# A change to a kernel

A Trainium2 kernel in raw Bass. Each change is traced through the code before it is run; then its result is given, and at the end why.

## The inputs

From the reference program:

~~~python
kernel_name = 'mk_vit_tower_cls_d1_tok_img256_r4_f965d7'
~~~

The reference program's inputs, by name, type and shape:

~~~text
x: float32 [32, 64, 64, 3]
cls_tok: float32 [1, 1, 64]
L0_tok_fc0_w: float32 [3, 32]
L0_tok_fc0_b: float32 [32]
L0_tok_sw0: float32 [32, 32, 20, 20]
L0_tok_cw0: float32 [32, 32]
L0_tok_cb0: float32 [32]
L0_tok_sw1: float32 [32, 32, 20, 20]
L0_tok_cw1: float32 [32, 32]
L0_tok_cb1: float32 [32]
L0_tok_sw2: float32 [32, 32, 20, 20]
L0_tok_cw2: float32 [32, 32]
L0_tok_cb2: float32 [32]
L0_tok_sw3: float32 [32, 32, 20, 20]
L0_tok_cw3: float32 [32, 32]
L0_tok_cb3: float32 [32]
L0_tok_fc1_w: float32 [32, 64]
L0_tok_fc1_b: float32 [64]
L0_tok_fc2_w: float32 [64, 1]
L0_tok_fc2_b: float32 [1]
L0_attn_w_qkv: float32 [64, 192]
L0_attn_b_qkv: float32 [192]
L0_attn_w_proj: float32 [64, 64]
L0_attn_b_proj: float32 [64]
L0_ffn_gate_w: float32 [64, 64]
L0_ffn_lattice_weights: float32 [64, 64, 64]
L0_ffn_out_w: float32 [64, 64]
L0_ffn_out_b: float32 [64]
L0_ffn_ln_g: float32 [64]
L0_ffn_ln_b: float32 [64]
~~~

## The kernel

This version passes the check below. Parts that the changes do not touch are left out, as marked.

~~~python
from contextlib import ExitStack
import concourse.bass as bass
from concourse import mybir
NIMG, GRID, CH, MODES, LAYERS = 32, 64, 32, 20, 4
FC = 64
RI = 2
B4 = 4
NG = 4
GIMG = B4 * NG
PASSES = NIMG // GIMG
PIX = GRID * GRID
BANK = 512
# ... lines 13 to 15 left out
KOUT = RI * MODES
Q = 32
# ... lines 18 to 25 left out
LAST = MODES - B4
# ... lines 27 to 32 left out
TOK = GRID + 1
HEADS, HD = 8, 8
EXPERTS, TOPK = 64, 6
RADIUS = 32
EPS = 1e-5
NT = NIMG * TOK
BC = 4
NC = NIMG // BC
CT = BC * TOK
NZ = 5
ZT = NT // NZ
VH = HD + 1
LW = EXPERTS + 2
SENTINEL = -3.0e38
LB = 8
LK = NIMG // LB
PAIRS = EXPERTS // 2
PROJECT_AT = [(k + 2) * PAIRS + 8 + 2 * i for k in range(LK - 1) for i in range(LB // BC)]
ADD_AT = [n + 2 for n in PROJECT_AT]
CENTRE_AT = [(k + 2) * PAIRS + 14 for k in range(LK - 1)]
FINISH_AT = [(k + 2) * PAIRS + 20 for k in range(LK - 1)]
ZR = 6
LN_STEP = 13
SELECTED = EXPERTS // 8
LAG = 3
TAIL_LOADS = 13
# ... lines 59 to 62 left out
AX = mybir.AxisListType
class Count:
    def __init__(self, sem, per_turn, unit=1, credit=0):
        self.sem, self.stride, self.unit, self.credit = sem, per_turn * unit, unit, credit
# ... lines 67 to 75 left out
def vit_kernel(nc, coords_w, coords_c, expand0, fc0_t, tables, spec_w, fc1_w, fc1_b, fc2_w, fc2_b,
# ... lines 77 to 80 left out
    with ctx:
        def sb(name, shape, dt=F32):
            return ctx.enter_context(nc.sbuf_tensor(name, shape, dt))
        def sem(name):
            return ctx.enter_context(nc.semaphore(name))
        X = sb("X", [128, NG, B4, 4, 4, GRID])
# ... lines 87 to 90 left out
        MIXED = sb("MIXED", [128, MIXB * 128])
# ... lines 92 to 103 left out
        DW = sb("DW", [128, 2, 2 * Q])
        EW = sb("EW", [128, 3 * GRID])
        ident = sb("ident", [128, 128])
        TABLES = sb("TABLES", [128, LAYERS, TABLE])
        E0 = sb("E0", [128, OCT, 128])
        F0 = sb("F0", [CH, OCT, Q])
        W0 = sb("W0", [128, OCT, CH])
        W1 = sb("W1", [128, FC])
# ... lines 112 to 118 stand in the diff
        HM = sb("HM", [GRID, HEADS])
        OUTSIDE = sb("OUTSIDE", [TOK, TOK])
        BAND4 = sb("BAND4", [TOK, 4 * TOK])
        T1 = work[:, 0:5120].rearrange("p (s a b) -> p s a b", s=2, a=KOUT)
        TR = work[:, 5120:10240].rearrange("p (r a b c) -> p r a b c", r=2, a=B4, b=MODES)
        PSALL = ctx.enter_context(nc.psum_tensor("PSALL", [128, 8, BANK], F32))
        PS = [PSALL[:, i, :] for i in range(8)]
# ... lines 126 to 128 left out
        NF = GIMG * FB // 2
        xp_ready, c_full = Count(sem("pixels_on_partitions"), GIMG), Count(sem("columns_full"), ROUNDS)
        z_ready = Count(sem("rows_on_partitions"), GIMG)
# ... lines 132 to 144 left out
        fc1_full, fc1_ready = Count(sem("fc1_full"), NF), Count(sem("fc1_ready"), NF)
        fc2_full, fc2_ready = Count(sem("fc2_full"), GIMG), Count(sem("fc2_ready"), GIMG)
        ho_out = Count(sem("hidden_stored"), NG, unit=128)
        arena = X[:].rearrange("p g b q c w -> p (g b q c w)")
        H = arena[0:TOK, 0:2048].rearrange("p (b d) -> p b d", b=NIMG)
        Y = arena[0:TOK, 2048:6144].rearrange("p (b t d) -> p b t d", b=NIMG, t=2)
        TMP = arena[0:TOK, 6144:8192].rearrange("p (b d) -> p b d", b=NIMG)
        YT = arena[:, 8192:8192 + NT]
        QTW = arena[:, 10272:10272 + NT + 128]
        QT = QTW[0:GRID, 0:NT]
        KT = arena[0:GRID, 12352:12352 + NT]
        V = T1[0:TOK, 0].rearrange("p a b -> p (a b)")[:, 0:NIMG * HEADS * VH].rearrange("p (b h e) -> p b h e", b=NIMG, h=HEADS)
        VZ = T1[:, 0].rearrange("p a b -> p (a b)")
        O = T1[0:TOK, 1].rearrange("p a b -> p (a b)")[:, 0:2048].rearrange("p (b d) -> p b d", b=NIMG)
        modes_mem = TR.rearrange("p r a b c -> p (r a b c)")
        KMZ = modes_mem[:, 0:2 * HEADS * CT].rearrange("p (r h t) -> p r h t", r=2, h=HEADS)
        KM = KMZ[0:GRID]
        sw_mem = SW[:].rearrange("p a b c -> p (a b c)")
        HT = HEADS * TOK
        PR = sw_mem[0:TOK, 0:4 * HT].rearrange("p (r h t) -> p r h t", r=4, h=HEADS)
        PTZ = sw_mem[:, 4 * HT:6 * HT].rearrange("p (r h t) -> p r h t", r=2, h=HEADS)
        PT = PTZ[0:TOK]
        NV = TMP
        OT = MIXED[0:GRID, 0:2 * CT].rearrange("p (r t) -> p r t", r=2)
        LG = arena[0:TOK, 12352:12352 + NIMG * LW].rearrange("p (b e) -> p b e", b=NIMG)
        LR = MIXED[0:TOK, 0:NIMG * LW].rearrange("p (b e) -> p b e", b=NIMG)
        SC = arena[0:TOK, 10272:10272 + NIMG * EXPERTS].rearrange("p (b e) -> p b e", b=NIMG)
        SC2 = T1[0:TOK].rearrange("p s a b -> p (s a b)")[:, 0:2 * NIMG * EXPERTS].rearrange("p (b t e) -> p b t e", b=NIMG, t=2)
        ZX = modes_mem[:, NT:NT + ZR * ZT].rearrange("p (r t) -> p r t", r=ZR)
        LT = modes_mem[:, 0:NT]
        SHM = sw_mem[:, 0:NT // 2].bitcast(BF16)
        SLOZ = sw_mem[:, NT // 2:NT].bitcast(BF16)
        SLO = SLOZ[0:EXPERTS]
        REST = sw_mem[:, 6 * HT + 2048:6 * HT + 2048 + NT]
        WE = spec_mem[:, 0:EXPERTS // 2 * GRID].rearrange("p (e d) -> p e d", d=GRID)
        SEL = sw_mem[:, 6 * HT:6 * HT + 2048].bitcast(BF16).rearrange("p (e n) -> p e n", n=128)
        SQ = T1[0:TOK].rearrange("p s a b -> p (s a b)")[:, 0:NIMG * GRID].rearrange("p (b d) -> p b d", b=NIMG)
        M8 = spec_mem[0:TOK, 2560:2560 + NIMG * 8].rearrange("p (b e) -> p b e", b=NIMG)
        smx = sb("smx", [TOK, NIMG, HEADS])
        emx = sb("emx", [TOK, NIMG, HEADS])
# ... lines 185 to 190 stand in the diff
        nv_full, nv_ready, em_ready, nw_ready = sem("outside_full"), sem("outside_ready"), sem("exp_max_ready"), sem("outside_weighed")
        ones_set = sem("ones_set")
        high_ready, rest_ready, mid_ready, lo_ready = sem("high_ready"), sem("rest_ready"), sem("middle_ready"), sem("low_ready")
        dve_step = sem("dve_step")
        var_ready, dev_ready = sem("variance_ready"), sem("deviation_ready")
        centred, squared, y_ready = sem("centred"), sem("squared"), sem("layernorm_ready")
        hb_ready, hl_ready, ob_ready = sem("residual_and_bias_ready"), sem("residual_and_shift_ready"), sem("output_bias_ready")
        sum_ready, mean_ready, square_sum_ready = sem("sums_ready"), sem("means_ready"), sem("square_sums_ready")
        inverse_ready, half_ready = sem("inverse_deviations_ready"), sem("first_half_normalized")
        chosen, weighed, ln_ready, scaled = sem("chosen"), sem("chosen_weighed"), sem("last_layernorm_ready"), sem("last_scaled")
        yt_full, yt_ready = sem("yt_full"), sem("yt_ready")
        q_full, q_ready = sem("q_full"), sem("q_ready")
        k_full, k_ready = sem("k_full"), sem("k_ready")
        v_full, v_ready = sem("v_full"), sem("v_ready")
        km_ready, s_full, s_ready = sem("masked_keys_ready"), sem("scores_full"), sem("scores_ready")
        max_ready, sub_ready, exp_ready = sem("max_ready"), sem("shifted_ready"), sem("exp_ready")
        pt_full, pt_ready = sem("pt_full"), sem("pt_ready")
        o_full, o_ready = sem("o_full"), sem("o_ready")
        ot_full, ot_ready = sem("ot_full"), sem("ot_ready")
        pj_full, pj_ready = sem("projected_full"), sem("projected_ready")
        lg_full, lg_ready = sem("logits_full"), sem("logits_ready")
        le_ready, lx_ready, sc_ready = sem("shifted_logits_ready"), sem("exp_logits_ready"), sem("expert_scores_ready")
        st_full, lo_copied = sem("st_full"), sem("low_rest_copied")
        bc_full, zx_ready, zx_used = sem("broadcast_full"), sem("zx_ready"), sem("zx_used")
        lt_full, lt_ready = sem("lt_full"), sem("lt_ready")
        f_full, f_ready = sem("ffn_full"), sem("ffn_ready")
        out_ready, last_ready, out_stored = sem("out_ready"), sem("last_chunk_ready"), sem("out_stored")
        SPR = [PSALL[:, 2 * i:2 * i + 2, 0:4 * TOK] for i in range(2)]
        PTP = PSALL[:, 4:6, 0:4 * TOK]
        def straight(eng, i):
            at = 64 * (i // 2) + RI * LAST
            eng.dma_start(MODE[0][at:at + RI * B4, i % 2].rearrange("p k o -> p (k o)"),
                          MIXED[NG * i:128:GIMG, LAST // B4 * MODES * CH:]).then_inc(straight_in.sem, 16)
        def tail_sync(sp):
            sp.dma_start(H[1:TOK, NIMG - B4:], hidden_tokens[:, NIMG - B4:]).then_inc(last_h_in, 16)
            sp.dma_start(WE, w_expert).then_inc(we_in, 16)
            for k in range(LK):
                a = slice(k * LB, (k + 1) * LB)
                if k < LK - 1:
                    sp.wait_ge(out_ready, k + 1)
                else:
                    sp.wait_ge(last_ready, 1)
                sp.dma_start(out.rearrange("b t d -> t b d")[:, a], TMP[:, a]).then_inc(out_stored, 16)
# ... lines 234 to 252 stand in the diff
                    b = c * BC + i
                    m = pe.matmul(PS[4][0:TOK, i * GRID:(i + 1) * GRID], YT[0:GRID, b * TOK:(b + 1) * TOK],
                                  WQKV[:, 2 * GRID:3 * GRID], start=True, stop=True)
                m.then_inc(v_full, 1)
            def outside_sums(c):
                pe.wait_ge(v_ready, c + 1)
                if c >= 2:
                    pe.wait_ge(nv_ready, c - 1)
                pe.matmul(PS[5 + c % 2][0:TOK, 0:BC * GRID].rearrange("p (b h e) -> p b h e", b=BC, h=HEADS), OUTSIDE[:],
                          V[:, c * BC:(c + 1) * BC, :, 0:HD], start=True, stop=True).then_inc(nv_full, 1)
            for c in range(NC + 2):
                if c < NC:
                    pe.wait_ge(y_ready, c * BC // LB + 1)
# ... lines 266 to 272 left out
            def scores(b):
                if b == 0:
                    pe.wait_ge(q_ready, NC)
                    pe.wait_ge(k_ready, NC)
                    pe.wait_ge(v_ready, NC)
                    pe.wait_ge(yt_ready, NC)
                    pe.wait_ge(nv_ready, NC)
                    pe.wait_ge(ones_set, 1)
                if b % BC == 0:
                    pe.wait_ge(km_ready, HEADS * (b // BC + 1))
# ... lines 283 to 289 stand in the diff
                for hf in range(2):
                    m = pe.matmul(SPR[b % 2][:, hf, :], QTW[:, b * TOK:b * TOK + 128],
                                  KMZ[:, b // BC % 2, 4 * hf:4 * hf + 4, b % BC * TOK:(b % BC + 1) * TOK],
                                  start=True, stop=True)
                m.then_inc(s_full, 1)
            def turn_probs(b):
# ... lines 296 to 298 left out
                for h in range(HEADS):
                    m = pe.transpose(PTP[0:TOK, h // 4, h % 4 * TOK:(h % 4 + 1) * TOK], PR[:, b % 4, h, :],
                                     ident[0:TOK, 0:TOK])
                m.then_inc(pt_full, 1)
            def values(b):
# ... lines 304 to 306 left out
                for h in range(HEADS):
                    at, v = (b % BC * HEADS + h) * VH, (b * HEADS + h) * VH
# ... lines 309 to 378 left out
            def output_projection(c):
# ... lines 380 to 388 left out
                m.then_inc(f_full, 1)
            for n in range(0, NZ * PAIRS + 4, 2):
                if n in PROJECT_AT:
                    output_projection(PROJECT_AT.index(n))
                if n < NZ * PAIRS:
                    broadcast(n)
                    broadcast(n + 1)
                if n >= 4:
                    expert_products(n - 4)
# ... lines 398 to 406 stand in the diff
                nc.scalar.copy(YT[0:rows, c * CT:(c + 1) * CT], PS[c % 2][0:rows, 0:CT]).then_inc(yt_ready, 1)
            def deviation(n, k):
# ... lines 409 to 420 stand in the diff
                nc.scalar.activation(QT[:, c * CT:(c + 1) * CT], PS[2][0:GRID, 0:CT], ACT.Identity, bias=BQK[:, 0:1]
                                     ).then_inc(q_ready, 1)
                act.wait_ge(k_full, c + 1)
                nc.scalar.activation(KT[:, c * CT:(c + 1) * CT], PS[3][0:GRID, 0:CT], ACT.Identity, bias=BQK[:, 1:2]
                                     ).then_inc(k_ready, 1)
                if c:
# ... lines 427 to 437 stand in the diff
                    if r == 0 and c:
                        act.wait_ge(s_full, c * BC)
                    mask_keys(c + 1, range(2 * r, 2 * r + 2))
                if 1 <= i <= NIMG:
                    b = i - 1
                    act.wait_ge(sub_ready, b + 1)
                    nc.scalar.activation(PR[:, b % 4], PR[:, b % 4], ACT.Exp).then_inc(exp_ready, 1)
                    if b % BC == BC - 1:
                        a = slice(b - BC + 1, b + 1)
                        nc.scalar.activation(emx[:, a], smx[:, a], ACT.Exp, scale=-1.0).then_inc(em_ready, 1)
                if i >= LAG and i - LAG < NIMG:
                    b = i - LAG
                    act.wait_ge(pt_full, b + 1)
# ... lines 451 to 483 left out
            for z in range(NZ):
                if z >= 2:
                    deviation(2, z - 2)
                act.wait_ge(zx_used, (z + 1) * PAIRS // 2)
                nc.scalar.copy(LT[:, z * ZT:(z + 1) * ZT], PS[4 + z % 2][:, 0:ZT]).then_inc(lt_ready, 1)
            deviation(2, LK - 1)
        def outside_sums_out(act, c):
            act.wait_ge(nv_full, c + 1)
            nc.scalar.copy(NV[:, c * BC:(c + 1) * BC, :], PS[5 + c % 2][0:TOK, 0:BC * GRID].rearrange("p (b d) -> p b d", b=BC)
                           ).then_inc(nv_ready, 1)
        def turn_out(act, c):
            act.wait_ge(ot_full, c + 1)
            nc.scalar.copy(OT[:, c % 2, :], PS[7][0:GRID, 0:CT]).then_inc(ot_ready, 1)
        def tail_pool(pool):
            pool.wait_ge(tail_w, 16 * TAIL_LOADS)
            def square(n, k):
# ... lines 500 to 508 stand in the diff
                nc.gpsimd.tensor_tensor(NV[:, a].rearrange("p b (h e) -> p (b h) e", h=HEADS),
                                        NV[:, a].rearrange("p b (h e) -> p (b h) e", h=HEADS),
                                        emx[:, a].rearrange("p b h -> p (b h)").unsqueeze(2).broadcast_to([TOK, BC * HEADS, HD]),
                                        ALU.mult).then_inc(nw_ready, 1)
            pool.wait_ge(nv_ready, NC)
            for i in range(LN_STEP + LK * LB):
                if i < NIMG:
                    pool.wait_ge(max_ready, i + 1)
                    nc.gpsimd.tensor_tensor(PR[:, i % 4], PR[:, i % 4],
                                            smx[:, i, :].unsqueeze(2).broadcast_to([TOK, HEADS, TOK]),
                                            ALU.subtract).then_inc(sub_ready, 1)
                if i < 2 * SELECTED:
                    r, e = 64 * (i // SELECTED), i % SELECTED * 8
                    pool.wait_ge(sub_ready, i + 1)
                    nc.gpsimd.tensor_copy(SEL[r:r + EXPERTS].rearrange("p a n -> p (a n)").rearrange("p (e n) -> p e n", e=EXPERTS)[:, e:e + 8],
# ... lines 524 to 529 stand in the diff
                    square(1, (i - LN_STEP - 3) // LB)
            for k in range(LK):
                a = slice(k * LB, (k + 1) * LB)
                pool.wait_ge(chosen, k + 1)
                pool.wait_ge(lx_ready, k + 1)
                nc.gpsimd.tensor_tensor(SC[:, a], SC[:, a], TMP[:, a], ALU.mult).then_inc(weighed, 1)
            pool.wait_ge(weighed, LK)
            nc.gpsimd.memset(SLOZ[EXPERTS:128], 0.0).then_inc(zeros_set, 1)
            pool.wait_ge(zeros_set, 1)
            for c in range(NC):
                t = slice(c * CT, (c + 1) * CT)
                pool.wait_ge(lo_copied, c + 1)
                nc.gpsimd.tensor_tensor(SLO[:, t], REST[0:EXPERTS, t], SLO[:, t], ALU.subtract).then_inc(lo_ready, 1)
# ... lines 543 to 555 left out
        def tail_vector(dve):
            steps = [0]
            def link(ins):
                steps[0] += 1
                ins.then_inc(dve_step, 1)
                dve.wait_ge(dve_step, steps[0])
            def over(x, n=LB):
                return x.unsqueeze(2).broadcast_to([TOK, n, GRID])
            def rows(x, n):
                return x.unsqueeze(1).broadcast_to([TOK, n, GRID])
            def centre(src, k):
                a = slice(k * LB, (k + 1) * LB)
# ... lines 568 to 732 stand in the diff
            def load_coords(p):
                sp.dma_start(COORDS.rearrange("p s h u c v -> p (s h u c v)"), coords_w[p]).then_inc(xw_in.sem, 16)
                sp.dma_start(XC[:].rearrange("p b c w -> p (b c w)"), coords_c[p]).then_inc(xc_in.sem, 16)
            load_coords(0)
            for dst, src in [(DW, dft_w), (TABLES, tables)]:
                sp.dma_start(dst[:], src).then_inc(first_consts, 16)
            for dst, src in [(E0, expand0), (F0, fc0_t), (EW, idft_w), (ident, ident_in),
                             (W1, fc1_w), (B1, fc1_b), (W2, fc2_w), (B2, fc2_b)]:
                sp.dma_start(dst[:], src).then_inc(consts, 16)
            sp.wait_ge(ring_zeroed, 1)
# ... lines 743 to 781 left out
            for p in range(PASSES):
                for l in range(LAYERS):
                    layer(p, l)
                    if l == LAYERS - 1 and p + 1 < PASSES:
                        turn.wait(ih_full, 6)
                        load_coords(p + 1)
                    turn.next()
# ... lines 789 to 794 stand in the diff
                            sp.dma_start(
                                hid_scr[p, n].rearrange("b (j q d n) -> q d j b n", j=2, q=2, d=4)[q, d],
                                HO[Q * d:Q * d + 2, :, 256 * q:256 * q + 256]).then_inc(ho_out.sem, 16)
                passes.next()
            sp.wait_ge(ho_out.sem, PASSES * NG * 128)
            tail_sync(sp)
        @block.tensor
        def _(pe):
            pe.sem_inc(piece_used.sem, piece_used.credit)
            pe.sem_inc(x_full.sem, x_full.credit)
# ... lines 805 to 831 left out
            def rows(l, k):
                r = k // 2
                cols.wait(z_ready, k + 1)
                if k % 2 == 0:
                    if r < 2:
                        turn.wait(g_ready, 0)
                    else:
                        turn.wait(sp_ready, r - 1)
                m = dft_rows(l, spec_bank[r % 2], k % 2 * SPW, Z[:, k % 4])
                if k % 2:
                    m.then_inc(sp_full.sem, 1)
# ... lines 843 to 1093 left out
        def _(dve):
# ... lines 1095 to 1130 left out
            def layer(l):
                if l:
                    for k in range(4):
                        pixels_onto_partitions(k)
                    for r in range(ROUNDS):
# ... lines 1136 to 1138 left out
                        for i in range(2):
                            rows_onto_partitions(Z[:, (2 * r + i) % 4], 0, i).then_inc(z_ready.sem, 1)
                        if 2 * r + 4 < GIMG:
                            pixels_onto_partitions(2 * r + 4)
                            pixels_onto_partitions(2 * r + 5)
                for n in range(NG):
# ... lines 1145 to 1150 stand in the diff
                layer(0)
                turn.next()
                for l in range(1, LAYERS):
                    layer(l)
                    turn.next()
                    cols.next()
                if p + 1 < PASSES:
                    first_rows_onto_partitions()
                for m in range(GIMG):
                    if m % 4 == 0 and m:
# ... lines 1161 to 1177 stand in the diff
            tail_pool(pool)
def row_of(layer, p, q, c):
    return 16 * p + 4 * q + c if layer % 2 else 4 * p + 16 * q + c
def constants():
    import numpy as np
    w = np.arange(GRID)
# ... lines 1184 to 1196 left out
    twice = np.where(k == 0, 1.0, 2.0)[:, None]
    idft_w = np.zeros((2, RI, Q, GRID))
    idft_w[:, 0, 0:MODES], idft_w[:, 1, 0:MODES] = twice * cos.T, -twice * sin.T
    rows = np.zeros((LAYERS, 128, KOUT + 4 * Q), f)
    for l in range(LAYERS):
        forward = [row_of(l, p, 2 * half + q, c) for half in range(2) for p in range(4) for q in range(2) for c in range(4)]
        forward = np.array(forward).reshape(2, Q)
        inverse = [row_of(l, 2 * half + p, q, 2 * t + c)
                   for half in range(2) for p in range(2) for t in range(SETS) for q in range(4) for c in range(2)]
        inverse = np.array(inverse).reshape(2, Q)
# ... lines 1207 to 1221 left out
    rows = d.pop("rows")
# ... lines 1223 to 1258 left out
    d["gate_w"], d["out_w"] = ffn["gate_w"].T, np.tile(ffn["out_w"].T, (2, 1))
    d["w_expert"] = ffn["lattice_weights"].reshape(EXPERTS // 2, 128, GRID).transpose(1, 0, 2)
    d["out_b"], d["ln_g"], d["ln_b"] = every(ffn["out_b"]), every(ffn["ln_g"]), every(ffn["ln_b"])
    d["cls_rows"] = np.tile(a["cls_tok"].reshape(1, 1, GRID), (1, NIMG, 1))
# ... lines 1263 to 1280 left out
~~~

## The check

Each version is built for the chip and then run in the instruction-level simulator with its race detector on. The run must end, and the outputs must be finite and agree with the reference within bounds. A version can fail by a data race, a semaphore race, a deadlock, NaN or inf, wrong values, a read of memory that it has not written, or a refusal by the build. The simulator fills memory that was never written with NaN and refuses most reads of bytes that still belong to an earlier tile. The race detector takes semaphore waits and drains, with what follows from them, as order. Queue order serves between TensorE's matmuls and transposes, except in the row-tile case below; on another engine it does not order a compute instruction's write after an earlier compute instruction's read, whatever the distance. It also counts as data races, when nothing orders them, two engines on one PSUM bank and 32-partition quadrant, reads included; two matmuls from different row tiles of one tiling mode into one bank and quadrant; and two Pool instructions in which different Q7 cores both read or both write the same 16 partitions, the cores being counted from each operand's start partition. A wait on an engine's compute instruction covers its earlier compute instructions. Most reads of SBUF or PSUM bytes last written under another tensor's name are refused, padding included.

## Change 1, to the kernel above

~~~diff
--- before.py
+++ after.py
@@ -112,7 +112,8 @@
         B1 = sb("B1", [128, 1])
         W2 = sb("W2", [128, CH])
         B2 = sb("B2", [128, 1])
-        WQKV, WP = sb("WQKV", [GRID, 3 * GRID]), sb("WP", [GRID, GRID])
+        WQKVZ, WP = sb("WQKV", [128, 3 * GRID]), sb("WP", [GRID, GRID])
+        WQKV = WQKVZ[0:GRID]
         BQK, BV, BP = sb("BQK", [GRID, 2]), sb("BV", [TOK, GRID]), sb("BP", [TOK, GRID])
         GATE, WO, OB = sb("GATE", [GRID, EXPERTS]), sb("WO", [128, GRID]), sb("OB", [TOK, GRID])
         LNG, LNB = sb("LNG", [TOK, GRID]), sb("LNB", [TOK, GRID])
@@ -185,6 +186,7 @@
         rden = sb("rden", [TOK, NIMG, HEADS])
         st = sb("st", [TOK, 4, NIMG])
         h_in, last_h_in, tail_w = sem("tokens_loaded"), sem("last_tokens_loaded"), sem("tail_weights_loaded")
+        middle_h_in, wide_zeroed, keys_clear = sem("middle_tokens_loaded"), sem("qkv_rows_zeroed"), sem("keys_place_clear")
         hidden_tokens = hid_scr.rearrange("p g b (h w) -> h (p g b) w", w=GRID)
         keys_zeroed, probs_zeroed = sem("lower_keys_zeroed"), sem("lower_probabilities_zeroed")
         we_in, sel_ready, zeros_set = sem("expert_weights_loaded"), sem("selector_ready"), sem("low_zeros_set")
@@ -234,19 +236,20 @@
             sp.wait_ge(out_stored, 16 * LK)
         def tail_tensor(pe):
             pe.wait_ge(tail_w, 16 * TAIL_LOADS)
+            pe.wait_ge(wide_zeroed, 1)
             def transposes(c, src, width, dst, full):
                 for i in range(BC):
                     m = pe.transpose(dst[0:width, i * TOK:(i + 1) * TOK], src(c * BC + i), ident[0:TOK, 0:TOK])
                 m.then_inc(full, 1)
             def qkv(c):
                 pe.wait_ge(yt_ready, c + 1)
-                x = YT[0:GRID, c * CT:(c + 1) * CT]
+                x = YT[:, c * CT:(c + 1) * CT]
                 if c:
                     pe.wait_ge(q_ready, c)
-                pe.matmul(PS[2][0:GRID, 0:CT], WQKV[:, 0:GRID], x, start=True, stop=True).then_inc(q_full, 1)
+                pe.matmul(PS[2][:, 0:CT], WQKVZ[:, 0:2 * GRID], x, start=True, stop=True).then_inc(q_full, 1)
                 if c:
                     pe.wait_ge(k_ready, c)
-                pe.matmul(PS[3][0:GRID, 0:CT], WQKV[:, GRID:2 * GRID], x, start=True, stop=True).then_inc(k_full, 1)
+                pe.matmul(PS[3][:, 0:CT], WQKVZ[:, GRID:3 * GRID], x, start=True, stop=True).then_inc(k_full, 1)
                 if c:
                     pe.wait_ge(v_ready, c)
                 for i in range(BC):
@@ -283,7 +286,7 @@
                 if b == 0:
                     pe.wait_ge(keys_zeroed, 1)
                     pe.wait_ge(probs_zeroed, 1)
-                    for i in range(10):
+                    for i in range(4):
                         pe.matmul(SPR[0][:, 0, :], ident[:], KMZ[:, 0, 0:4, 0:TOK], start=True, stop=True)
                 if b >= 2:
                     pe.wait_ge(s_ready, b - 1)
@@ -398,9 +401,6 @@
             for c in range(len(PROJECT_AT), NC):
                 output_projection(c)
         def tail_scalar(act):
-            act.wait_ge(ho_out.sem, (PASSES * NG - 1) * ho_out.stride // NG)
-            act.dma_start(H[0:1], cls_rows).then_inc(h_in, 16)
-            act.dma_start(H[1:TOK, 0:NIMG - B4], hidden_tokens[:, 0:NIMG - B4]).then_inc(h_in, 16)
             act.wait_ge(tail_w, 16 * TAIL_LOADS)
             def feature_rows(c, rows, done):
                 act.wait_ge(yt_full, done + c + 1)
@@ -409,12 +409,20 @@
                 a = slice(k * LB, (k + 1) * LB)
                 act.wait_ge(var_ready, n * LK + k + 1)
                 nc.scalar.activation(st[:, 2, a], st[:, 1, a], ACT.Sqrt).then_inc(dev_ready, 1)
-            deviation(0, 0)
-            deviation(0, 1)
+            def mask_keys(c, heads):
+                for h in heads:
+                    nc.scalar.activation(KM[:, c % 2, h, :], KT[:, c * CT:(c + 1) * CT], ACT.Copy,
+                                         scale=HM[:, h:h + 1]).then_inc(km_ready, 1)
+            for k in range(LK - 1):
+                deviation(0, k)
             feature_rows(0, GRID, 0)
-            for k in range(2, LK):
-                deviation(0, k)
             for c in range(NC):
+                if c == 3:
+                    deviation(0, LK - 1)
+                    act.wait_ge(keys_clear, 1)
+                    act.wait_ge(k_ready, 1)
+                if c >= 4:
+                    mask_keys(0, range(2 * (c - 4), 2 * (c - 3)))
                 if c + 1 < NC:
                     feature_rows(c + 1, GRID, 0)
                 act.wait_ge(q_full, c + 1)
@@ -427,11 +435,6 @@
                     outside_sums_out(act, c - 1)
             outside_sums_out(act, NC - 1)
             act.wait_ge(k_ready, NC)
-            def mask_keys(c, heads):
-                for h in heads:
-                    nc.scalar.activation(KM[:, c % 2, h, :], KT[:, c * CT:(c + 1) * CT], ACT.Copy,
-                                         scale=HM[:, h:h + 1]).then_inc(km_ready, 1)
-            mask_keys(0, range(HEADS))
             for i in range(LN_STEP + LK * LB):
                 if i < NIMG - BC:
                     c, r = i // BC, i % BC
@@ -500,9 +503,19 @@
                 a = slice(k * LB, (k + 1) * LB)
                 pool.wait_ge(centred, n * LK + k + 1)
                 nc.gpsimd.tensor_tensor(Y[:, a, 1, :] if n < 2 else SQ[:, a], TMP[:, a], TMP[:, a], ALU.mult).then_inc(squared, 1)
-            for k in range(LK):
+            for k in range(LK - 1):
                 square(0, k)
-            nc.gpsimd.tensor_tensor(H, H, BP[:].unsqueeze(1).broadcast_to([TOK, NIMG, GRID]), ALU.add).then_inc(hb_ready, 1)
+            pool.wait_ge(squared, LK - 1)
+            pool.wait_ge(ho_out.sem, PASSES * ho_out.stride)
+            pool.sem_inc(keys_clear, 1)
+            nc.gpsimd.memset(KMZ[GRID:128], 0.0).then_inc(keys_zeroed, 1)
+            pool.wait_ge(keys_zeroed, 1)
+            nc.gpsimd.memset(PTZ[GRID:128], 0.0).then_inc(probs_zeroed, 1)
+            pool.wait_ge(probs_zeroed, 1)
+            square(0, LK - 1)
+            def residual_and_bias(k):
+                a = slice(k * LB, (k + 1) * LB)
+                nc.gpsimd.tensor_tensor(H[:, a], H[:, a], BP[:].unsqueeze(1).broadcast_to([TOK, LB, GRID]), ALU.add).then_inc(hb_ready, 1)
             def weigh_outside(c):
                 a = slice(c * BC, (c + 1) * BC)
                 pool.wait_ge(em_ready, c + 1)
@@ -524,6 +537,8 @@
                                           ident[r:r + EXPERTS, r + e:r + e + 8].unsqueeze(2).broadcast_to([EXPERTS, 8, GRID])
                                           ).then_inc(sel_ready, 1)
                     pool.wait_ge(sel_ready, i + 1)
+                if i < NIMG and i % LB == 5:
+                    residual_and_bias(i // LB)
                 if BC <= i <= NIMG and i % BC == min(1, NIMG - i):
                     weigh_outside(i // BC - 1)
                 if i > LN_STEP and (i - LN_STEP - 3) % LB == 0:
@@ -568,165 +583,181 @@
                 link(nc.vector.reduce_sum(st[:, 0, a], src[:, a], AX.X))
                 link(nc.vector.tensor_scalar(st[:, 0, a], st[:, 0, a], 1.0 / GRID, None, ALU.mult))
                 nc.vector.tensor_tensor(TMP[:, a], src[:, a], over(st[:, 0, a]), ALU.subtract).then_inc(centred, 1)
-            def deviations(squares, n, k):
+            def variances(squares, n, k):
                 a = slice(k * LB, (k + 1) * LB)
                 dve.wait_ge(squared, n * LK + k + 1)
                 link(nc.vector.reduce_sum(st[:, 1, a], squares[:, a], AX.X))
                 nc.vector.tensor_scalar(st[:, 1, a], st[:, 1, a], 1.0 / GRID, EPS, ALU.mult, ALU.add).then_inc(var_ready, 1)
+            def deviations(n, k):
+                a = slice(k * LB, (k + 1) * LB)
                 dve.wait_ge(dev_ready, n * LK + k + 1)
                 link(nc.vector.reciprocal(st[:, 3, a], st[:, 2, a]))
                 return a
-            dve.wait_ge(tail_w, 16 * TAIL_LOADS)
-            dve.wait_ge(h_in, 32)
-            for k in range(LK + 1):
-                if k == LK - 1:
-                    dve.wait_ge(last_h_in, 16)
-                if k < LK:
-                    centre(H, k)
-                if k:
-                    a = deviations(Y[:, :, 1, :], 0, k - 1)
-                    nc.vector.tensor_tensor(Y[:, a, 0, :], TMP[:, a], over(st[:, 3, a]), ALU.mult).then_inc(y_ready, 1)
-            nc.vector.memset(V[:, :, :, HD:VH], 1.0).then_inc(ones_set, 1)
-            nc.vector.memset(KMZ[GRID:128], 0.0).then_inc(keys_zeroed, 1)
-            nc.vector.memset(PTZ[GRID:128], 0.0).then_inc(probs_zeroed, 1)
-            for c in range(NC):
-                heads = lambda x: x.rearrange("p b (h e) -> p b h e", h=HEADS)
-                dve.wait_ge(v_full, c + 1)
-                nc.vector.tensor_tensor(V[:, c * BC:(c + 1) * BC, :, 0:HD],
-                                        heads(PS[4][0:TOK, 0:BC * GRID].rearrange("p (b d) -> p b d", b=BC)),
-                                        heads(rows(BV[:], BC)), ALU.add).then_inc(v_ready, 1)
-            def attended(c):
-                a = slice(c * BC, (c + 1) * BC)
-                heads = lambda x: x.rearrange("p b (h e) -> p (b h) e", h=HEADS)
-                sums = PS[6][0:TOK, 0:BC * HEADS * VH].rearrange("p (n e) -> p n e", e=VH)
-                inverse = rden[:, a, :].rearrange("p b h -> p (b h)")
-                dve.wait_ge(o_full, (c + 1) * BC)
-                nc.vector.reciprocal(inverse.unsqueeze(2), sums[:, :, HD:VH])
-                dve.wait_ge(nw_ready, c + 1)
-                link(nc.vector.tensor_tensor(heads(O[:, a, :]), sums[:, :, 0:HD], heads(NV[:, a, :]), ALU.subtract))
-                nc.vector.tensor_tensor(heads(O[:, a, :]), heads(O[:, a, :]),
-                                        inverse.unsqueeze(2).broadcast_to([TOK, BC * HEADS, HD]), ALU.mult).then_inc(o_ready, 1)
-            def residual(c):
-                a = slice(c * BC, (c + 1) * BC)
-                dve.wait_ge(pj_full, c + 1)
-                if c == 0:
-                    dve.wait_ge(hb_ready, 1)
-                nc.vector.tensor_tensor(H[:, a, :], PS[7][0:TOK, 0:BC * GRID].rearrange("p (b d) -> p b d", b=BC),
-                                        H[:, a, :], ALU.add).then_inc(pj_ready, 1)
-            for i in range(LN_STEP + LK * LB + 3):
-                if i < NIMG:
-                    dve.wait_ge(s_full, i + 1)
-                    if i >= 4:
-                        dve.wait_ge(pt_full, i - 3)
-                    nc.vector.tensor_tensor(
-                        PR[:, i % 4].rearrange("p (a h) t -> p a (h t)", a=2), SPR[i % 2][0:TOK],
-                        BAND4[:].unsqueeze(1).broadcast_to([TOK, 2, 4 * TOK]), ALU.mult).then_inc(s_ready, 1)
-                    dve.wait_ge(s_ready, i + 1)
-                    nc.vector.reduce_max(smx[:, i, :], PR[:, i % 4], AX.X).then_inc(max_ready, 1)
-                if LAG + 1 <= i <= NIMG + LAG and (i - LAG - 1) % BC == BC - 1:
-                    attended((i - LAG - 1) // BC)
-                if LAG + 2 < i < NIMG + LAG + 3 and (i - LAG - 3) % BC == BC - 1:
-                    residual((i - LAG - 3) // BC)
-                if i >= LN_STEP:
-                    k, step = (i - LN_STEP) // LB, (i - LN_STEP) % LB
-                    a, past = slice(k * LB, (k + 1) * LB), slice((k - 1) * LB, k * LB)
-                    if k < LK and step == 0:
-                        dve.wait_ge(pj_ready, (k + 1) * LB // BC)
-                        nc.vector.reduce_sum(st[:, 0, a], H[:, a], AX.X).then_inc(sum_ready, 1)
-                    if k < LK and step == 1:
-                        dve.wait_ge(sum_ready, k + 1)
-                        nc.vector.tensor_scalar(st[:, 0, a], st[:, 0, a], 1.0 / GRID, None, ALU.mult).then_inc(mean_ready, 1)
-                    if k < LK and step == 2:
-                        dve.wait_ge(mean_ready, k + 1)
-                        nc.vector.tensor_tensor(TMP[:, a], H[:, a], over(st[:, 0, a]), ALU.subtract).then_inc(centred, 1)
-                    if k < LK and step == 5:
-                        dve.wait_ge(squared, LK + k + 1)
-                        nc.vector.reduce_sum(st[:, 1, a], Y[:, a, 1, :], AX.X).then_inc(square_sum_ready, 1)
-                    if k < LK and step == 6:
-                        dve.wait_ge(square_sum_ready, k + 1)
-                        nc.vector.tensor_scalar(st[:, 1, a], st[:, 1, a], 1.0 / GRID, EPS, ALU.mult, ALU.add).then_inc(var_ready, 1)
-                    if k and step == 0:
-                        dve.wait_ge(dev_ready, LK + k)
-                        nc.vector.reciprocal(st[:, 3, past], st[:, 2, past]).then_inc(inverse_ready, 1)
-                    if k and step in (1, 2):
-                        at = slice((k - 1) * LB + (step - 1) * BC, (k - 1) * LB + step * BC)
-                        dve.wait_ge(inverse_ready, k)
-                        nc.vector.tensor_tensor(Y[:, at], TMP[:, at].unsqueeze(2).broadcast_to([TOK, BC, 2, GRID]),
-                                                st[:, 3, at].unsqueeze(2).unsqueeze(3).broadcast_to([TOK, BC, 2, GRID]), ALU.mult
-                                                ).then_inc(half_ready if step == 1 else y_ready, 1)
-            link(nc.vector.memset(LG[:, :, EXPERTS:LW], SENTINEL))
-            def choose(k):
-                a = slice(k * LB, (k + 1) * LB)
-                dve.wait_ge(lg_ready, (k + 1) * LB // BC)
-                for b in range(k * LB, (k + 1) * LB):
-                    m = nc.vector.max(M8[:, b, :], LG[:, b, 0:EXPERTS])
-                link(m)
-                link(nc.vector.tensor_tensor(SC[:, a], LG[:, a, 0:EXPERTS],
-                                             M8[:, a, 0:1].broadcast_to([TOK, LB, EXPERTS]), ALU.subtract))
-                dve.sem_inc(le_ready, 1)
-                link(nc.vector.memset(M8[:, a, TOPK:8], SENTINEL))
-                for b in range(k * LB, (k + 1) * LB):
-                    m = nc.vector.match_replace(LR[:, b, :], M8[:, b, :], LG[:, b, :], -SENTINEL)
-                link(m)
-                nc.vector.tensor_tensor(TMP[:, a], LR[:, a, 0:EXPERTS], LG[:, a, 0:EXPERTS], ALU.not_equal).then_inc(chosen, 1)
-            def expert_scores(k):
-                a = slice(k * LB, (k + 1) * LB)
-                dve.wait_ge(weighed, k + 1)
-                link(nc.vector.reduce_sum(st[:, 0, a], SC[:, a], AX.X))
-                link(nc.vector.reciprocal(st[:, 3, a], st[:, 0, a]))
-                for b in range(k * LB, (k + 1) * LB, BC):
-                    a, twice = slice(b, b + BC), [TOK, BC, 2, EXPERTS]
-                    nc.vector.tensor_tensor(SC2[:, a], SC[:, a].unsqueeze(2).broadcast_to(twice),
-                                            st[:, 3, a].unsqueeze(2).unsqueeze(3).broadcast_to(twice), ALU.mult).then_inc(sc_ready, 1)
-            def high_and_middle(k):
-                for c in range(k * LB // BC, (k + 1) * LB // BC):
-                    t = slice(c * CT, (c + 1) * CT)
-                    dve.wait_ge(high_ready, c + 1)
-                    nc.vector.tensor_tensor(REST[:, t], PS[6 + c % 2][:, 0:CT], SHM[:, t], ALU.subtract).then_inc(rest_ready, 1)
-                    dve.wait_ge(rest_ready, c + 1)
-                    nc.vector.tensor_copy(SHM[64:128, t], REST[64:128, t]).then_inc(mid_ready, 1)
-            for k in range(LK + 2):
-                if k < LK:
-                    choose(k)
-                if 1 <= k <= LK:
-                    expert_scores(k - 1)
-                if k >= 2:
-                    high_and_middle(k - 2)
-            F = SC
-            def add_projection(c):
-                a = slice(c * BC, (c + 1) * BC)
-                if c == 0:
-                    dve.wait_ge(ob_ready, 1)
-                dve.wait_ge(f_full, c + 1)
-                nc.vector.tensor_tensor(F[:, a, :], PS[6 + c % 2][0:TOK, 0:BC * GRID].rearrange("p (b d) -> p b d", b=BC),
-                                        F[:, a, :], ALU.add).then_inc(f_ready, 1)
-            def centre_last(k):
-                dve.wait_ge(f_ready, (k + 1) * LB // BC)
-                centre(F, k)
-            def finish_last(k):
-                a = deviations(SQ, 2, k)
-                nc.vector.tensor_tensor(TMP[:, a], TMP[:, a], over(st[:, 3, a]), ALU.mult).then_inc(ln_ready, 1)
-            for n in range(NZ * PAIRS):
-                z = n // PAIRS
-                dve.wait_ge(bc_full, n + 1)
-                if n >= ZR and n % 2 == 0:
-                    dve.wait_ge(zx_used, (n - ZR) // 2 + 1)
-                nc.vector.tensor_tensor(ZX[:, n % ZR, :], PS[n % 4][:, 0:ZT], YT[:, z * ZT:(z + 1) * ZT], ALU.mult
-                                        ).then_inc(zx_ready, 1)
-                if n in ADD_AT:
-                    add_projection(ADD_AT.index(n))
-                if n in CENTRE_AT:
-                    centre_last(CENTRE_AT.index(n))
-                if n in FINISH_AT:
-                    finish_last(FINISH_AT.index(n))
-            for c in range(len(ADD_AT), NC):
-                add_projection(c)
-            centre_last(LK - 1)
-            finish_last(LK - 1)
-            a = slice(NIMG - LB, NIMG)
-            dve.wait_ge(ln_ready, LK)
-            link(nc.vector.tensor_tensor(TMP[:, a], TMP[:, a], rows(LNG[:], LB), ALU.mult))
-            nc.vector.tensor_tensor(TMP[:, a], TMP[:, a], H[:, a], ALU.add).then_inc(last_ready, 1)
+            def first_norm(k):
+                a = deviations(0, k)
+                nc.vector.tensor_tensor(Y[:, a, 0, :], TMP[:, a], over(st[:, 3, a]), ALU.mult).then_inc(y_ready, 1)
+            def in_head(m):
+                if m in (9, 10):
+                    if m == 9:
+                        dve.wait_ge(fc1_full.sem, fc1_full.stride + GIMG)
+                        dve.wait_ge(h_in, 32)
+                    centre(H, m - 9)
+                if m in (11, 12):
+                    variances(Y[:, :, 1, :], 0, m - 11)
+                if m == 15:
+                    dve.wait_ge(middle_h_in, 16)
+                    centre(H, 2)
+            def tail():
+                dve.wait_ge(tail_w, 16 * TAIL_LOADS)
+                variances(Y[:, :, 1, :], 0, 2)
+                for k in range(LK - 1):
+                    first_norm(k)
+                nc.vector.memset(V[:, :, :, HD:VH], 1.0).then_inc(ones_set, 1)
+                for c in range(NC):
+                    heads = lambda x: x.rearrange("p b (h e) -> p b h e", h=HEADS)
+                    if c == 2:
+                        dve.wait_ge(last_h_in, 16)
+                        centre(H, LK - 1)
+                        variances(Y[:, :, 1, :], 0, LK - 1)
+                    if c == 4:
+                        first_norm(LK - 1)
+                    dve.wait_ge(v_full, c + 1)
+                    nc.vector.tensor_tensor(V[:, c * BC:(c + 1) * BC, :, 0:HD],
+                                            heads(PS[4][0:TOK, 0:BC * GRID].rearrange("p (b d) -> p b d", b=BC)),
+                                            heads(rows(BV[:], BC)), ALU.add).then_inc(v_ready, 1)
+                def attended(c):
+                    a = slice(c * BC, (c + 1) * BC)
+                    heads = lambda x: x.rearrange("p b (h e) -> p (b h) e", h=HEADS)
+                    sums = PS[6][0:TOK, 0:BC * HEADS * VH].rearrange("p (n e) -> p n e", e=VH)
+                    inverse = rden[:, a, :].rearrange("p b h -> p (b h)")
+                    dve.wait_ge(o_full, (c + 1) * BC)
+                    nc.vector.reciprocal(inverse.unsqueeze(2), sums[:, :, HD:VH])
+                    dve.wait_ge(nw_ready, c + 1)
+                    link(nc.vector.tensor_tensor(heads(O[:, a, :]), sums[:, :, 0:HD], heads(NV[:, a, :]), ALU.subtract))
+                    nc.vector.tensor_tensor(heads(O[:, a, :]), heads(O[:, a, :]),
+                                            inverse.unsqueeze(2).broadcast_to([TOK, BC * HEADS, HD]), ALU.mult).then_inc(o_ready, 1)
+                def residual(c):
+                    a = slice(c * BC, (c + 1) * BC)
+                    dve.wait_ge(pj_full, c + 1)
+                    dve.wait_ge(hb_ready, c * BC // LB + 1)
+                    nc.vector.tensor_tensor(H[:, a, :], PS[7][0:TOK, 0:BC * GRID].rearrange("p (b d) -> p b d", b=BC),
+                                            H[:, a, :], ALU.add).then_inc(pj_ready, 1)
+                for i in range(LN_STEP + LK * LB + 3):
+                    if i < NIMG:
+                        dve.wait_ge(s_full, i + 1)
+                        if i >= 4:
+                            dve.wait_ge(pt_full, i - 3)
+                        nc.vector.tensor_tensor(
+                            PR[:, i % 4].rearrange("p (a h) t -> p a (h t)", a=2), SPR[i % 2][0:TOK],
+                            BAND4[:].unsqueeze(1).broadcast_to([TOK, 2, 4 * TOK]), ALU.mult).then_inc(s_ready, 1)
+                        dve.wait_ge(s_ready, i + 1)
+                        nc.vector.reduce_max(smx[:, i, :], PR[:, i % 4], AX.X).then_inc(max_ready, 1)
+                    if LAG + 1 <= i <= NIMG + LAG and (i - LAG - 1) % BC == BC - 1:
+                        attended((i - LAG - 1) // BC)
+                    if LAG + 2 < i < NIMG + LAG + 3 and (i - LAG - 3) % BC == BC - 1:
+                        residual((i - LAG - 3) // BC)
+                    if i >= LN_STEP:
+                        k, step = (i - LN_STEP) // LB, (i - LN_STEP) % LB
+                        a, past = slice(k * LB, (k + 1) * LB), slice((k - 1) * LB, k * LB)
+                        if k < LK and step == 0:
+                            dve.wait_ge(pj_ready, (k + 1) * LB // BC)
+                            nc.vector.reduce_sum(st[:, 0, a], H[:, a], AX.X).then_inc(sum_ready, 1)
+                        if k < LK and step == 1:
+                            dve.wait_ge(sum_ready, k + 1)
+                            nc.vector.tensor_scalar(st[:, 0, a], st[:, 0, a], 1.0 / GRID, None, ALU.mult).then_inc(mean_ready, 1)
+                        if k < LK and step == 2:
+                            dve.wait_ge(mean_ready, k + 1)
+                            nc.vector.tensor_tensor(TMP[:, a], H[:, a], over(st[:, 0, a]), ALU.subtract).then_inc(centred, 1)
+                        if k < LK and step == 5:
+                            dve.wait_ge(squared, LK + k + 1)
+                            nc.vector.reduce_sum(st[:, 1, a], Y[:, a, 1, :], AX.X).then_inc(square_sum_ready, 1)
+                        if k < LK and step == 6:
+                            dve.wait_ge(square_sum_ready, k + 1)
+                            nc.vector.tensor_scalar(st[:, 1, a], st[:, 1, a], 1.0 / GRID, EPS, ALU.mult, ALU.add).then_inc(var_ready, 1)
+                        if k and step == 0:
+                            dve.wait_ge(dev_ready, LK + k)
+                            nc.vector.reciprocal(st[:, 3, past], st[:, 2, past]).then_inc(inverse_ready, 1)
+                        if k and step in (1, 2):
+                            at = slice((k - 1) * LB + (step - 1) * BC, (k - 1) * LB + step * BC)
+                            dve.wait_ge(inverse_ready, k)
+                            nc.vector.tensor_tensor(Y[:, at], TMP[:, at].unsqueeze(2).broadcast_to([TOK, BC, 2, GRID]),
+                                                    st[:, 3, at].unsqueeze(2).unsqueeze(3).broadcast_to([TOK, BC, 2, GRID]), ALU.mult
+                                                    ).then_inc(half_ready if step == 1 else y_ready, 1)
+                link(nc.vector.memset(LG[:, :, EXPERTS:LW], SENTINEL))
+                def choose(k):
+                    a = slice(k * LB, (k + 1) * LB)
+                    dve.wait_ge(lg_ready, (k + 1) * LB // BC)
+                    for b in range(k * LB, (k + 1) * LB):
+                        m = nc.vector.max(M8[:, b, :], LG[:, b, 0:EXPERTS])
+                    link(m)
+                    link(nc.vector.tensor_tensor(SC[:, a], LG[:, a, 0:EXPERTS],
+                                                 M8[:, a, 0:1].broadcast_to([TOK, LB, EXPERTS]), ALU.subtract))
+                    dve.sem_inc(le_ready, 1)
+                    link(nc.vector.memset(M8[:, a, TOPK:8], SENTINEL))
+                    for b in range(k * LB, (k + 1) * LB):
+                        m = nc.vector.match_replace(LR[:, b, :], M8[:, b, :], LG[:, b, :], -SENTINEL)
+                    link(m)
+                    nc.vector.tensor_tensor(TMP[:, a], LR[:, a, 0:EXPERTS], LG[:, a, 0:EXPERTS], ALU.not_equal).then_inc(chosen, 1)
+                def expert_scores(k):
+                    a = slice(k * LB, (k + 1) * LB)
+                    dve.wait_ge(weighed, k + 1)
+                    link(nc.vector.reduce_sum(st[:, 0, a], SC[:, a], AX.X))
+                    link(nc.vector.reciprocal(st[:, 3, a], st[:, 0, a]))
+                    for b in range(k * LB, (k + 1) * LB, BC):
+                        a, twice = slice(b, b + BC), [TOK, BC, 2, EXPERTS]
+                        nc.vector.tensor_tensor(SC2[:, a], SC[:, a].unsqueeze(2).broadcast_to(twice),
+                                                st[:, 3, a].unsqueeze(2).unsqueeze(3).broadcast_to(twice), ALU.mult).then_inc(sc_ready, 1)
+                def high_and_middle(k):
+                    for c in range(k * LB // BC, (k + 1) * LB // BC):
+                        t = slice(c * CT, (c + 1) * CT)
+                        dve.wait_ge(high_ready, c + 1)
+                        nc.vector.tensor_tensor(REST[:, t], PS[6 + c % 2][:, 0:CT], SHM[:, t], ALU.subtract).then_inc(rest_ready, 1)
+                        dve.wait_ge(rest_ready, c + 1)
+                        nc.vector.tensor_copy(SHM[64:128, t], REST[64:128, t]).then_inc(mid_ready, 1)
+                for k in range(LK + 2):
+                    if k < LK:
+                        choose(k)
+                    if 1 <= k <= LK:
+                        expert_scores(k - 1)
+                    if k >= 2:
+                        high_and_middle(k - 2)
+                F = SC
+                def add_projection(c):
+                    a = slice(c * BC, (c + 1) * BC)
+                    if c == 0:
+                        dve.wait_ge(ob_ready, 1)
+                    dve.wait_ge(f_full, c + 1)
+                    nc.vector.tensor_tensor(F[:, a, :], PS[6 + c % 2][0:TOK, 0:BC * GRID].rearrange("p (b d) -> p b d", b=BC),
+                                            F[:, a, :], ALU.add).then_inc(f_ready, 1)
+                def centre_last(k):
+                    dve.wait_ge(f_ready, (k + 1) * LB // BC)
+                    centre(F, k)
+                def finish_last(k):
+                    variances(SQ, 2, k)
+                    a = deviations(2, k)
+                    nc.vector.tensor_tensor(TMP[:, a], TMP[:, a], over(st[:, 3, a]), ALU.mult).then_inc(ln_ready, 1)
+                for n in range(NZ * PAIRS):
+                    z = n // PAIRS
+                    dve.wait_ge(bc_full, n + 1)
+                    if n >= ZR and n % 2 == 0:
+                        dve.wait_ge(zx_used, (n - ZR) // 2 + 1)
+                    nc.vector.tensor_tensor(ZX[:, n % ZR, :], PS[n % 4][:, 0:ZT], YT[:, z * ZT:(z + 1) * ZT], ALU.mult
+                                            ).then_inc(zx_ready, 1)
+                    if n in ADD_AT:
+                        add_projection(ADD_AT.index(n))
+                    if n in CENTRE_AT:
+                        centre_last(CENTRE_AT.index(n))
+                    if n in FINISH_AT:
+                        finish_last(FINISH_AT.index(n))
+                for c in range(len(ADD_AT), NC):
+                    add_projection(c)
+                centre_last(LK - 1)
+                finish_last(LK - 1)
+                a = slice(NIMG - LB, NIMG)
+                dve.wait_ge(ln_ready, LK)
+                link(nc.vector.tensor_tensor(TMP[:, a], TMP[:, a], rows(LNG[:], LB), ALU.mult))
+                nc.vector.tensor_tensor(TMP[:, a], TMP[:, a], H[:, a], ALU.add).then_inc(last_ready, 1)
+            return in_head, tail
         block = ctx.enter_context(nc.Block())
         @block.sync
         def _(sp):
@@ -789,6 +820,13 @@
                     if l + 1 < LAYERS or p + 1 < PASSES:
                         load_pieces((l + 1) % LAYERS)
                 for n in range(NG):
+                    if p == PASSES - 1 and n == 1:
+                        sp.wait_ge(ho_out.sem, ho_out.stride)
+                        sp.dma_start(H[0:1], cls_rows).then_inc(h_in, 16)
+                        sp.dma_start(H[1:TOK, 0:GIMG], hidden_tokens[:, 0:GIMG]).then_inc(h_in, 16)
+                    if p == PASSES - 1 and n == NG - 1:
+                        sp.wait_ge(ho_out.sem, ho_out.stride + 128 * n)
+                        sp.dma_start(H[1:TOK, GIMG:NIMG - B4], hidden_tokens[:, GIMG:NIMG - B4]).then_inc(middle_h_in, 16)
                     passes.wait(fc2_ready, B4 * (n + 1))
                     for d in range(4):
                         for q in range(2):
@@ -1145,6 +1183,7 @@
                     for y in range(2):
                         for x in range(2):
                             inverse_rows_out(n, y, x)
+            in_head, tail = tail_vector(dve)
             first_rows_onto_partitions()
             first_weights()
             for p in range(PASSES):
@@ -1161,17 +1200,21 @@
                         passes.wait(ho_out, m // 4)
                     if m == 1 and p + 1 < PASSES:
                         first_weights()
+                    if p == PASSES - 1:
+                        in_head(m)
                     passes.wait(fc2_full, m + 1)
                     nc.vector.tensor_scalar(HO[:, m % 4, :], PS[m % 2], B2[:, 0:1], None, ALU.add
                                             ).then_inc(fc2_ready.sem, 1)
                 passes.wait(ho_out, NG)
                 passes.next()
-            tail_vector(dve)
+            tail()
         @block.gpsimd
         def _(pool):
+            nc.gpsimd.memset(WQKVZ[GRID:128], 0.0).then_inc(wide_zeroed, 1)
+            pool.wait_ge(wide_zeroed, 1)
             nc.gpsimd.memset(SW[:], 0.0).then_inc(ring_zeroed, 1)
             pool.wait_ge(ring_zeroed, 1)
-            for dst, src in [(WQKV, w_qkv), (BQK, b_qk), (BV, b_v), (WP, w_proj), (BP, b_proj), (GATE, gate_w),
+            for dst, src in [(WQKVZ[0:GRID], w_qkv), (BQK, b_qk), (BV, b_v), (WP, w_proj), (BP, b_proj), (GATE, gate_w),
                              (WO, out_w), (OB, out_b), (LNG, ln_g), (LNB, ln_b), (HM, head_mask),
                              (OUTSIDE, outside), (BAND4, band4)]:
                 pool.dma_start(dst[:], src).then_inc(tail_w, 16)
~~~

### Trace

1. Hunks in order.
   - WQKV becomes the lower half of `WQKVZ` [128, 192].
   - Semaphores `middle_h_in`, `wide_zeroed`, `keys_clear` are added.
   - PE: q and k matmuls use K=128 and M=128 into PS[2] and PS[3]; warm-up matmuls go from 10 to 4.
   - Scalar: H loads are removed, `deviation(0, 3)` moves to c=3, head masks for chunk 0 move to c=4..7.
   - Pool: memsets of KMZ and PTZ arrive from DVE; the bias add on H is split in four.
   - DVE: `deviations` is split; `in_head` runs inside the fc2 loop; chunk 3 of the first norm moves among the V chunks.
   - Sync: H loads are placed at n=1 and n=3 of the last pass.
   - DVE main and Pool start: `in_head`, `tail`, the WQKVZ memset.

2. WQKVZ. `WQKV` [64, 192] F32 took 768 bytes per partition, reserved on every partition, so there is no growth. Rows 64:128 are written by the Pool memset, rows 0:64 by DMA, both under that name. PE waits `tail_w` 208 and `wide_zeroed` 1 before any use. The next Pool memset, SW, starts at partition 0 while this one starts at 64, so different cores meet on partitions 64 up; `pool.wait_ge(wide_zeroed, 1)` stands between. Closed.

3. Are YT rows 64:128 written and finite? `feature_rows(c, GRID, 0)` writes rows 0:64 only. YT is arena 8192:10272, in X's images 8 to 10 (1024 columns each), under X's name on all 128 partitions. X holds the finite activations fc1 consumed, and `QTW[:, ...]` relies on the same kind of residue against zero key rows. Zero weight rows give exact zeros. Output rows 0:64 are q (columns 0:64) and k (columns 64:128); rows 64:128 are unread. N=260 fits a bank, and scalar still reads PS[2][0:64] after `q_full`; PE rewrites after `q_ready` c. The next overwriters, scores, wait `q_ready` and `k_ready` 8. Closed.

4. Sync's early H writes. H is arena 0:2048, images 0 and 1. At p=1, n=1, sync has passed `passes.wait(fc2_ready, 4)`, so fc2 for images 0..3 is done, and their fc1 reads before that. The X[:, n, b] image order in fc1 is in omitted lines; `hid_scr[p, n]` and `m % 4` agree with it. `ho_out.stride` is 4*128=512. Could pass 1's n=0 stores fill the 512 while a pass 0 store is outstanding? Each n issues 8 stores of 16, or 128. DVE ends pass 0 with `passes.wait(ho_out, NG)`, so pass 1's first `fc2_ready`, hence its stores, follow all 512. At n=3 the wait is 512+384=896, exactly all the stores issued so far. The read 16:28 covers groups 0..2 of pass 1. Closed.

5. `in_head` memory. At m=9, DVE has passed `fc2_full` 9, so images 0..8 are through fc2. Centre writes TMP (images 6, 7), and Pool's square writes Y (images 2..5). The extra `fc1_full.stride + GIMG` wait is 16 into the turn; FB is left out, but 2 steps per image would make that 8 images, and `fc2_full` 9 gives the same. H rows for k=0,1 are images 0..15, covered by `h_in` 32 (two DMAs, both needed). At m=15, `middle_h_in` covers 16:28 and k=2 needs 16:24. Closed.

6. Can `in_head` hang? At m=9, `h_in` needs sync at n=1, which needs `fc2_ready` 4: already given. At m=11 and m=12, `squared` 1 and 2 need Pool, which after its weight DMAs stands in `square(0, 0)` waiting on `centred`; m=9 and m=10 give that. At m=15, `middle_h_in` needs `fc2_ready` 12 and `ho_out` 896, both reached before. No cycle.

7. Pool tail: squares 0..2, `squared` 3, `ho_out` 1024, then `keys_clear`. Square 2 needs the centre at m=15. 1024 means all hidden stores landed, so the whole main phase is over before KMZ (work) and PTZ (SW memory) are touched. KMZ[64:128] starts at core 0 on partition 64, while a square's core 4 writes partition 64: the `squared` 3 wait separates them, and each memset is waited on before the next instruction. Scalar's masks write KM rows 0:64 after `keys_clear`; the memset owns 64:128, so they do not overlap. PT's row 64 is written by later probabilities, behind `probs_zeroed` through scores(0).

8. The Q, K, V loop with chunk 3 moved. DVE gives `y_ready` 3, ones, then c=0 and 1 (`v_ready` 2). At c=2 it waits `last_h_in`, centres images 24..31 and waits `squared` 4, from Pool's `square(0, 3)`; Pool needs nothing from this loop but that centre. Then `var_ready` 4. Scalar at c=2 needs `q_full` 3 and `nv_full` 2: PE needs `v_ready` 2 for `nv_full` 2 and `y_ready` 2 for chunk 3's transposes. Scalar at c=3 takes `var_ready` 4 and posts `dev_ready` 4. DVE then runs c=2 and c=3: `v_full` 4 needs qkv(3), and transposes(4) need only `y_ready` 3. At c=4, `first_norm(3)` gives `y_ready` 4, needed first by transposes(6). The exact iteration of qkv in the PE loop is left out, but neither a lag of one nor of two makes a cycle.

9. NV aliases TMP. Does scalar overwrite TMP[24:32] before `first_norm(3)` reads it? NV chunks 6 and 7 cover that range; `nv_full` 7 needs `v_ready` 7, after DVE's c=4. Chunks 0..5 cover TMP[0:24], whose norms precede `v_ready` 1. Squares of those were waited on by DVE. Closed.

10. Masks: c=4..7 issue heads 0-1, 2-3, 4-5, 6-7, giving `km_ready` 8 before the loop's chunk 1 masks. `act.wait_ge(k_ready, 1)` orders KT columns 0:260. The four warm-up matmuls follow `km_ready` 8 and `keys_zeroed`, so every KMZ row they read is set.

11. Bias add: Pool i=5, 13, 21, 29 posts `hb_ready` 1..4. DVE `residual(c)` falls at i=9+4c: c=0 at 9, c=2 at 17, c=4 at 25, c=6 at 33, each needing 1, 2, 3, 4. Pool i=29 needs `max_ready` 30 at DVE i=29, before 33. DVE's centre reads of H precede `nv_ready` 8, which Pool waited for. Could the SEL copy at start 64 overlap the bias add across cores? Before each copy stands `sub_ready` i+1, covering the earlier bias add, and after each copy its `sel_ready` wait. Closed.

12. Same-engine order on DVE: TMP from centre is re-read after `dev_ready`, which follows `squared` and `centred`; the Trainium skill warns (VectorE page) that the drain alone does not make a read-after-write safe, and these semaphore chains do. `variances(SQ, 2, k)` now sits in `finish_last`, the same sequence as before. `steps` is one closure shared by both functions, so `dve_step` stays consistent.

13. Weighing: no fault is met on the printed lines. The riskiest access is the early overwrite of X by H, TMP and Y in the last pass; `passes.wait(fc2_ready, 4)` and `fc2_full` 9 close it, given image order in the omitted fc1 code. The forecast is a pass.

Verdict before the run: it passes the check (chance of passing: 80 in 100).

### Result

The version passed the check. It also gave the right result on a Trainium2 chip.

## Why change 1 passed

A near version deadlocked:

~~~text
DeadlockException: Deadlock detected!
simulate(): machine quiescent with 43 timeline(s) still parked — deadlock:
  core 0 I-11004: parked on SemWait { wait: SyncWait { sync_type: semaphore, id: 154, ant_name: Some("outside_full"), wait_mode: sem_ge_imm, wait_value: Some(1), wait_reg: None }, receive_overhead_ns: 8 }
  core 0 I-12214: parked on SemWait { wait: SyncWait { sync_type: semaphore, id: 165, ant_name: Some("deviation_ready"), wait_mode: sem_ge_imm, wait_value: Some(4), wait_reg: None }, receive_overhead_ns: 7 }
[cut]
~~~

From that version to this one:

~~~diff
--- before.py
+++ after.py
@@ -613,11 +613,13 @@
                 for k in range(LK - 1):
                     first_norm(k)
-                dve.wait_ge(last_h_in, 16)
-                centre(H, LK - 1)
-                variances(Y[:, :, 1, :], 0, LK - 1)
-                first_norm(LK - 1)
                 nc.vector.memset(V[:, :, :, HD:VH], 1.0).then_inc(ones_set, 1)
                 for c in range(NC):
                     heads = lambda x: x.rearrange("p b (h e) -> p b h e", h=HEADS)
+                    if c == 2:
+                        dve.wait_ge(last_h_in, 16)
+                        centre(H, LK - 1)
+                        variances(Y[:, :, 1, :], 0, LK - 1)
+                    if c == 4:
+                        first_norm(LK - 1)
                     dve.wait_ge(v_full, c + 1)
                     nc.vector.tensor_tensor(V[:, c * BC:(c + 1) * BC, :, 0:HD],
~~~

The place where the near version broke was the cycle of DVE, the scalar engine and PE around chunk 3 of the first norm. `first_norm(LK - 1)` waits `dev_ready` 4. Scalar now posts it from `deviation(0, LK - 1)` at `c == 3`, behind the `outside_sums_out` calls of its iterations c=1 and c=2, which wait `nv_full` 1 and 2. PE's `outside_sums` posts those only after `pe.wait_ge(v_ready, c + 1)`, and DVE posts `v_ready` in its V loop.

The near version ran all of chunk 3's norm before that loop. DVE stood at `deviation_ready` 4 (I-12214), with `v_ready` still 0. Scalar stood at `outside_full` 1 (I-11004), ahead of `deviation(0, LK - 1)`. Those two parked waits are the printed ends of the cycle; PE's link comes from the code, since the message is cut.

Here `if c == 2:` lets two `v_ready` through before the variances, so `nv_full` 2 can come and scalar reaches c=3. `if c == 4:` puts the wait on `dev_ready` 4 after `v_ready` 4. PE's transposes first need `y_ready` 4 at chunk 6 (24 // 8 + 1), so the late norm blocks nothing needed sooner.

The rule, from the code: each engine runs its stream in order, so a wait may not precede an increment on which its own signal depends. The chip run also passed.

The trace in hindsight. Step 8 decided it: it follows `nv_full` 2 to `v_ready` 2, `dev_ready` 4 at scalar's c=3 and `y_ready` 4 at transposes(6), the chain that the near version closes into a cycle. Step 13 ranked the early overwrite of X as riskiest, while the near run broke at the chunk 3 order. Step 4 rested on left-out fc1 code for the image order, step 5 added a guess at `FB` that its `fc2_full` 9 argument does not need, and step 8 rested on PE's left-out iteration order. The pass settles those doubts for this version's outcome, though not the value of `FB`.

To carry over. When a normalization chunk is moved into or before a loop that feeds another engine, list what that engine must finish before it posts the awaited semaphore. Check that the waiting engine has already issued every increment this needs.
